# Reordering the attention step's tail on all engines: V transposes one step earlier, first two exponentials ahead of the context copy, weight splits and one rope multiply moved within the Vector stream

A Trainium2 kernel in raw Bass, reviewed for correctness before it was run.

## The reference

~~~python
import numpy as np
import jax
import jax.numpy as jnp
def _softmax(x, axis=-1):
    return jax.nn.softmax(x, axis=axis)
def _gelu(x):
    return jax.nn.gelu(x, approximate=True)
def _silu(x):
    return jax.nn.silu(x)
def _sigmoid(x):
    return jax.nn.sigmoid(x)
def _layernorm(x, axis=-1, eps=1e-05):
    m = jnp.mean(x, axis=axis, keepdims=True)
    v = jnp.var(x, axis=axis, keepdims=True)
    return (x - m) / jnp.sqrt(v + eps)
def _scatter_add(tgt, idx, src, axis=0):
    return tgt.at[idx].add(src)
def _segment_sum(src, seg, n):
    return jax.ops.segment_sum(src, seg, n)
kernel_name = 'mk_prb_d1_jaxref_r8_d83dfd'
def setup_inputs(seed: int=0):
    np.random.seed(seed)
    _w = jnp.asarray
    def _L0_attn_setup():
        import jax, jax.numpy as jnp
        import numpy as np
        H = 32
        G = 8
        D = 128
        HID = 512
        THETA = 10000.0
        def _rope(x, pos):
            half = D // 2
            inv_freq = 1.0 / THETA ** (jnp.arange(0, half, dtype=jnp.float32) / half)
            ang = pos[:, None].astype(jnp.float32) * inv_freq[None, :]
            cos = jnp.cos(ang)[None, None]
            sin = jnp.sin(ang)[None, None]
            x1, x2 = (x[..., :half], x[..., half:])
            return jnp.concatenate([x1 * cos - x2 * sin, x1 * sin + x2 * cos], axis=-1)
        key = jax.random.key(seed)
        ks = jax.random.split(key, 9)
        s = 0.02
        return {'hidden_states': jax.random.normal(ks[0], (1, 256, HID), jnp.float32), 'Wq': jax.random.normal(ks[1], (HID, H * D), jnp.float32) * s, 'bq': jnp.zeros((H * D,), jnp.float32), 'Wk': jax.random.normal(ks[2], (HID, G * D), jnp.float32) * s, 'bk': jnp.zeros((G * D,), jnp.float32), 'Wv': jax.random.normal(ks[3], (HID, G * D), jnp.float32) * s, 'bv': jnp.zeros((G * D,), jnp.float32), 'Wo': jax.random.normal(ks[4], (H * D, HID), jnp.float32) * s, 'bo': jnp.zeros((HID,), jnp.float32)}
    _L0_attn_in = _L0_attn_setup()
    def _L0_ffn_setup():
        import jax, jax.numpy as jnp
        import numpy as np
        ALPHA = 32
        R = 16
        SCALING = ALPHA / R
        key = jax.random.key(seed)
        k1, k2, k3, k4 = jax.random.split(key, 4)
        B_, S, D = (4, 256, 512)
        H, r, O = (8, R, 512)
        x = jax.random.normal(k1, (B_, S, D), dtype=jnp.float32)
        A = jax.random.normal(k2, (H, r, D), dtype=jnp.float32) * 0.02
        Bm = jax.random.normal(k3, (H, O, r), dtype=jnp.float32) * 0.02
        Wr = jax.random.normal(k4, (H, D), dtype=jnp.float32) * 0.02
        br = jnp.zeros((H,), dtype=jnp.float32)
        return {'x': x, 'A': A, 'B': Bm, 'Wr': Wr, 'br': br}
    _L0_ffn_in = _L0_ffn_setup()
    _d = {'L0_attn_hidden_states': _L0_attn_in['hidden_states'], 'L0_attn_Wq': _L0_attn_in['Wq'], 'L0_attn_bq': _L0_attn_in['bq'], 'L0_attn_Wk': _L0_attn_in['Wk'], 'L0_attn_bk': _L0_attn_in['bk'], 'L0_attn_Wv': _L0_attn_in['Wv'], 'L0_attn_bv': _L0_attn_in['bv'], 'L0_attn_Wo': _L0_attn_in['Wo'], 'L0_attn_bo': _L0_attn_in['bo'], 'L0_ffn_A': _L0_ffn_in['A'], 'L0_ffn_B': _L0_ffn_in['B'], 'L0_ffn_Wr': _L0_ffn_in['Wr'], 'L0_ffn_br': _L0_ffn_in['br']}
    _x0 = _d['L0_attn_hidden_states']
    _d['L0_attn_hidden_states'] = jax.random.normal(jax.random.fold_in(jax.random.key(seed), 1), (1, 1024, 512), dtype=_x0.dtype)
    del _x0
    return _d
def reference(L0_attn_hidden_states, L0_attn_Wq, L0_attn_bq, L0_attn_Wk, L0_attn_bk, L0_attn_Wv, L0_attn_bv, L0_attn_Wo, L0_attn_bo, L0_ffn_A, L0_ffn_B, L0_ffn_Wr, L0_ffn_br):
    def _L0_attn_ref(hidden_states, Wq, bq, Wk, bk, Wv, bv, Wo, bo):
        import jax, jax.numpy as jnp
        import numpy as np
        H = 32
        G = 8
        D = 128
        HID = 512
        THETA = 10000.0
        def _rope(x, pos):
            half = D // 2
            inv_freq = 1.0 / THETA ** (jnp.arange(0, half, dtype=jnp.float32) / half)
            ang = pos[:, None].astype(jnp.float32) * inv_freq[None, :]
            cos = jnp.cos(ang)[None, None]
            sin = jnp.sin(ang)[None, None]
            x1, x2 = (x[..., :half], x[..., half:])
            return jnp.concatenate([x1 * cos - x2 * sin, x1 * sin + x2 * cos], axis=-1)
        B, S, _ = hidden_states.shape
        R = H // G
        q = hidden_states @ Wq + bq
        k = hidden_states @ Wk + bk
        v = hidden_states @ Wv + bv
        q = q.reshape(B, S, H, D).transpose(0, 2, 1, 3)
        k = k.reshape(B, S, G, D).transpose(0, 2, 1, 3)
        v = v.reshape(B, S, G, D).transpose(0, 2, 1, 3)
        pos = jnp.arange(S)
        q = _rope(q, pos)
        k = _rope(k, pos)
        qg = q.reshape(B, G, R, S, D)
        scores = jnp.einsum('bgrsd,bgtd->bgrst', qg, k) / jnp.sqrt(jnp.float32(D))
        causal = jnp.tril(jnp.ones((S, S), dtype=bool))
        scores = jnp.where(causal[None, None, None], scores, jnp.finfo(scores.dtype).min)
        probs = jax.nn.softmax(scores, axis=-1)
        ctx = jnp.einsum('bgrst,bgtd->bgrsd', probs, v)
        ctx = ctx.reshape(B, H, S, D).transpose(0, 2, 1, 3).reshape(B, S, H * D)
        return ctx @ Wo + bo
    def _L0_ffn_ref(x, A, B, Wr, br):
        import jax, jax.numpy as jnp
        import numpy as np
        ALPHA = 32
        R = 16
        SCALING = ALPHA / R
        H = A.shape[0]
        router_logits = jnp.einsum('bsd,hd->bsh', x, Wr) + br
        scores = H * jax.nn.softmax(router_logits, axis=-1)
        low = jnp.einsum('bsd,hrd->bshr', x, A)
        out = jnp.einsum('bshr,hor,bsh->bso', low, B, scores)
        return SCALING * out
    x = L0_attn_hidden_states
    xn = _layernorm(x, axis=-1)
    x = x + _L0_attn_ref(xn, L0_attn_Wq, L0_attn_bq, L0_attn_Wk, L0_attn_bk, L0_attn_Wv, L0_attn_bv, L0_attn_Wo, L0_attn_bo) + _L0_ffn_ref(xn, L0_ffn_A, L0_ffn_B, L0_ffn_Wr, L0_ffn_br)
    return x
_drawn_inputs = setup_inputs
def setup_inputs(seed=0):
    import zlib
    import numpy as np
    out = dict(_drawn_inputs(seed))
    spreads = {'L0_attn_bq': (0.0, 0.8),
     'L0_attn_bk': (0.0, 0.8),
     'L0_attn_bv': (0.0, 0.1),
     'L0_attn_bo': (0.0, 0.1),
     'L0_ffn_br': (0.0, 0.1)}
    factors = {'L0_attn_Wq': 6.127, 'L0_attn_Wk': 5.973}
    for name, (base, spread) in spreads.items():
        noise = np.random.default_rng([zlib.crc32(name.encode()), seed]).standard_normal(out[name].shape)
        drawn = base * np.exp(spread * noise) if base else spread * noise
        out[name] = jnp.asarray(drawn.astype(out[name].dtype))
    for name, factor in factors.items():
        out[name] = (out[name] * factor).astype(out[name].dtype)
    return out
~~~

## The kernel before

This version passed the check below.

Parts that the change does not touch are left out, as marked.

~~~python
from contextlib import ExitStack
import numpy as np
import concourse.bass as bass
from concourse import mybir
F32 = mybir.dt.float32
F32R = mybir.dt.float32r
ALU = mybir.AluOpType
ACT = mybir.ActivationFunctionType
AX = mybir.AxisListType
P = 128
S, HID = 1024, 512
H, G, D = 32, 8, 128
R = H // G
E, RANK = 8, 16
ER = E * RANK
KT = HID // P
NT = S // P
HALF = S // 2
BLOCKS = NT * (NT + 1) // 2
EPS = 1e-5
ROOT_SCALE = float(D) ** -0.25
FFN_SCALE = 2.0 * E
MASKED = -1e30
UNITS = 2 + R
K_UNIT, V_UNIT, Q_UNIT = 0, 1, 2
PAIR = 2
PASSES = G // PAIR
STEPS = PAIR * NT
PT_SLOTS = 3
PRE_TURNS = NT + 1
V_TURN = 6
V_TURN_STEPS = (2, 6)
SPLIT_UNITS = {2: (0, 1), 3: (2, 3), 4: (4, 5)}
SPLIT_WO = {4: 0, 5: 1, 6: 2, 7: 3}
def gap_job(ls, gap, final=False):
    gl, i = divmod(ls, NT)
    k, part = {(0, "A"): (0, 0), (0, "B"): (0, 1), (0, "C"): (1, 0),
               (1, "A"): (1, 1), (1, "B"): (2, 0), (1, "C"): (2, 1)}[i % 2, gap]
    c, unit = divmod(3 * (i // 2) + k, UNITS)
    job = (gl + c, 1 - c, unit)
    return None if final and job[0] >= PAIR else (job, part)
def ended_job(ls, gap, final=False):
    found = gap_job(ls, gap, final)
    return found[0] if found and found[1] == 1 else None
def job_index(it, gl, c, unit):
    return it * (2 * UNITS * PAIR) + 2 * UNITS * gl + UNITS * c + unit
def rope_index(it, gl, c, unit):
    return it * (2 * (UNITS - 1) * PAIR) + 2 * (UNITS - 1) * gl + (UNITS - 1) * c + max(0, unit - 1)
def v_index(it, gl, c):
    return it * (2 * PAIR) + 2 * gl + c
def turn_local(ls, t, final):
    gl, i = divmod(ls, NT)
    in_final = final and gl == PAIR - 1
    return gl * (BLOCKS + 2) + i * (i + 1) // 2 + t + (i >= V_TURN_STEPS[0]) + (i >= V_TURN_STEPS[1] and not in_final)
def x_turn(n):
    return n + (n >= V_TURN)
def block_local(ls, t):
    gl, i = divmod(ls, NT)
    return gl * BLOCKS + i * (i + 1) // 2 + t
def half_slot(gl, c):
    return 2 if c else gl % 2
def score_base(i):
    return P if i == NT // 2 else 0
def score_parts(i):
    half = NT // 2
    if i < half:
        return [(0, max(2, i + 1))]
    cut = half - (i == half)
    return [(0, cut), (cut, i + 1)]
def key_blocks(t, gl, first, end):
    half = NT // 2
    blocks = t.rearrange("p s (b t) -> p (s b) t", t=P)
    places = [half_slot(gl, j // half) * half + j % half for j in range(first, end)]
    step = places[1] - places[0]
    return blocks[:, places[0]:places[-1] + 1:step, :]
def build(nc, x, wq, wk, wv, wo, biases, bo, cos_t, sin_t, aw, b_t, br, out):
    x_v = x.rearrange("a (n p) d -> p (a n) d", p=P)
    out_v = out.rearrange("a (n p) d -> p (a n) d", p=P)
    w_v = {K_UNIT: wk.rearrange("(k p) n -> p k n", p=P),
           V_UNIT: wv.rearrange("(k p) n -> p k n", p=P),
           Q_UNIT: wq.rearrange("(k p) n -> p k n", p=P)}
    aw_v = aw.rearrange("(k p) n -> p k n", p=P)
    with ExitStack() as ctx:
        def sb(name, shape, dt=F32):
            return ctx.enter_context(nc.sbuf_tensor(name, shape, dt))
        def ps(name, shape):
            return ctx.enter_context(nc.psum_tensor(name, shape, F32))
        def sem(name):
            return ctx.enter_context(nc.semaphore(name))
# ... lines 90 to 92 left out
        kT_lo = sb("kT_lo", [P, 3, HALF], F32R)
        v_hi = sb("v_hi", [P, 3, HALF // P, D], F32R)
        v_lo = sb("v_lo", [P, 3, HALF // P, D], F32R)
        qT_hi = sb("qT_hi", [P, R, S], F32R)
        qT_lo = sb("qT_lo", [P, R, S], F32R)
# ... lines 98 to 137 left out
        score_ps = [ps("score0", [P, S]), ps("score1", [P, S])]
        turn_ps = [ps("turn0", [P, HID]), ps("turn1", [P, HID])]
        ctx_ps = ps("ctx", [P, HID])
        proj_ps = ps("proj", [P, HALF])
# ... lines 142 to 150 left out
        scored = sem("scored")
        projected = sem("projected")
        block_summed = sem("block_summed")
        out_projected = sem("out_projected")
        gated_in = sem("gated_in")
        low_turned = sem("low_turned")
        ffn_out = sem("ffn_out")
        turn_hi = sem("turn_hi")
        exps = sem("exps")
        v_taken = sem("v_taken")
        swapped = sem("swapped")
        ctx_hi_done = sem("ctx_hi_done")
# ... lines 163 to 165 left out
        lowT_done = sem("lowT_done")
        turn_lo = sem("turn_lo")
        masked = sem("masked")
        max_done = sem("max_done")
# ... lines 170 to 187 left out
        def split_dst(gl, c, unit):
            if unit == K_UNIT:
                return kT_hi[:, half_slot(gl, c), :], kT_lo[:, half_slot(gl, c), :]
            h = unit - Q_UNIT
            return qT_hi[:, h, c * HALF:(c + 1) * HALF], qT_lo[:, h, c * HALF:(c + 1) * HALF]
        @block.sync
        def _(sp):
            def load_unit(g, u):
                view = w_v[min(u, Q_UNIT)]
                col = g * (R * D) + (u - Q_UNIT) * D if u >= Q_UNIT else g * D
                sp.dma_start(w_stage[:, u % 2], view[:, :, bass.ds(col, D)]).then_inc(w_loaded[u % 2], 16)
            def load_wo(g, h):
# ... lines 200 to 219 left out
            def one_pass(it, final):
                for gl in range(PAIR):
                    if final and gl == PAIR - 1:
                        break
                    for u in range(UNITS):
# ... lines 225 to 237 left out
        def _(pool):
# ... lines 239 to 248 left out
            def rope(it, gl, c, unit, times_sin=True):
# ... lines 250 to 262 left out
                pool.tensor_tensor(lo, straight[:, b], hi.bitcast(F32), ALU.subtract).then_inc(roped, 1)
            def set_biases(g, slot):
                pool.tensor_copy(bias_now[:, slot:slot + 1, :], bias_all[:, bass.ds(g, 1), :]).then_inc(biases_set, 1)
            pool.memset(ident[:], 0.0).then_inc(const_step, 1)
            pool.memset(mask[:], 0.0).then_inc(const_step, 1)
# ... lines 268 to 281 left out
            for n, u in enumerate((K_UNIT, *range(Q_UNIT, UNITS))):
                rope(0, 0, 0, u, times_sin=False)
                if 4 + n < NT:
                    add_bo(4 + n)
            rope(0, *ended_job(0, "B"))
            def one_pass(it, final):
                for ls in range(STEPS):
                    gl, i = divmod(ls, NT)
                    in_final = final and gl == PAIR - 1
                    job = ended_job(ls, "C", final)
                    if job and job[2] != V_UNIT:
                        rope(it, *job)
                    if not in_final:
                        for u in SPLIT_UNITS.get(i, ()):
                            split_unit(it, gl + 1, u)
                        if i == 1:
                            set_biases(it * PAIR + gl + 1, (gl + 1) % 2)
                        if i in SPLIT_WO:
                            split_wo(it, gl + 1, SPLIT_WO[i])
                    if final and ls == STEPS - 1:
                        break
                    for gap in "AB":
                        job = ended_job(ls + 1, gap, final)
                        if job and job[2] != V_UNIT:
                            rope(it, *job)
            with pool.Fori(0, PASSES - 1) as it:
# ... lines 308 to 310 left out
        def _(act):
            def take_job(it, gl, c, unit, parts=(0, 1)):
                if 0 in parts:
                    act.wait_ge(projected, job_index(it, gl, c, unit) + 1)
                bias = bias_now[:, gl % 2, unit:unit + 1]
                if unit == V_UNIT:
                    act.activation(vT[:, :], proj_ps[:, :], ACT.Identity, bias=bias).then_inc(v_taken, 1)
                    return
                n = rope_index(it, gl, c, unit)
                b = rope_index(0, gl, c, unit) % 2
                if 0 in parts and not (isinstance(n, int) and n < 2):
                    act.wait_ge(rope_summed, n - 1)
                m = D // 2
                for part in parts:
                    to, frm = (slice(0, m), slice(m, D)) if part == 0 else (slice(m, D), slice(0, m))
                    act.activation(rot[to, b, :], proj_ps[frm, :], ACT.Identity, bias=bias[frm]).then_inc(swapped, 1)
            def exp_head(it, ls, h):
                n = it * (STEPS * R) + ls * R + h
                w = (ls % NT + 1) * P
                act.wait_ge(max_done, n + 1)
                b = score_base(ls % NT)
                act.activation(probs[:, h, 0:w], score_ps[h % 2][:, b:b + w], ACT.Exp, bias=neg_max[:, h:h + 1],
                               accum_out=row_sum[:, h:h + 1]).then_inc(exps, 1)
            def v_turn_hi(it, ls, final):
                u = turn_local(ls, 0, final) - 1
                gl, i = divmod(ls, NT)
                slot = half_slot(gl + (i == V_TURN_STEPS[1]), i == V_TURN_STEPS[0])
                act.wait_ge(turned, it * (PAIR * (BLOCKS + 2)) + PRE_TURNS + u + 1)
                act.activation(v_hi[:, slot].rearrange("p b d -> p (b d)"), turn_ps[(PRE_TURNS + u) % 2][:, :],
                               ACT.Copy).then_inc(turn_hi, 1)
            act.dma_start(aw_sb[:], aw_v).then_inc(aw_loaded, 16)
            act.dma_start(bias_all[:], biases).then_inc(bias_loaded, 16)
# ... lines 343 to 350 left out
            def take_x(n):
                u = x_turn(n)
                act.wait_ge(turned, u + 1)
                if n >= 2:
                    act.wait_ge(gated_in, n - 1)
                src = turn_ps[u % 2][:, :].rearrange("p (k t) -> p k t", k=KT)
                act.activation(xT_f[:, n % 2], src, ACT.Copy).then_inc(xT_f_done, 1)
                act.activation(xT_hi[:, :, n * P:(n + 1) * P], src, ACT.Copy).then_inc(turn_hi, 1)
            take_std(0)
            for n in range(4):
                take_x(n)
            take_std(1)
            act.wait_ge(biases_set, 1)
            take_job(0, 0, 0, K_UNIT)
            take_x(4)
            take_job(0, 0, 0, V_UNIT)
            take_x(5)
            take_job(0, 0, 0, Q_UNIT)
            act.wait_ge(turned, V_TURN + 1)
            act.activation(v_hi[:, 0].rearrange("p b d -> p (b d)"), turn_ps[V_TURN % 2][:, :],
                           ACT.Copy).then_inc(turn_hi, 1)
            take_x(6)
            take_job(0, 0, 0, Q_UNIT + 1)
            take_x(7)
            take_job(0, 0, 0, Q_UNIT + 2)
            act.wait_ge(gate_step, 3)
            act.activation(logits[:], logits[:], ACT.Exp).then_inc(gate_exp, 1)
            take_job(0, 0, 0, Q_UNIT + 3)
            for b in range(2):
                act.wait_ge(low_turned, b + 1)
                act.activation(lowT[:, b * 4:(b + 1) * 4, :].rearrange("p n t -> p (n t)"), score_ps[b][:, HID:S],
                               ACT.Copy).then_inc(lowT_done, 1)
            for h in range(R):
                exp_head(0, 0, h)
            take_job(0, *ended_job(0, "B"))
            def one_pass(it, final):
                for ls in range(STEPS):
                    gl, i = divmod(ls, NT)
                    in_final = final and gl == PAIR - 1
                    if i in V_TURN_STEPS and not (in_final and i == V_TURN_STEPS[1]):
                        v_turn_hi(it, ls, final)
                    job = ended_job(ls, "C", final)
                    for t in range(i + 1):
                        u, p = turn_local(ls, t, final), block_local(ls, t)
                        act.wait_ge(turned, it * (PAIR * (BLOCKS + 2)) + PRE_TURNS + u + 1)
                        act.wait_ge(block_summed, it * (PAIR * BLOCKS) + p + 1)
                        act.activation(pT_hi[:, p % PT_SLOTS, :], turn_ps[(PRE_TURNS + u) % 2][:, :],
                                       ACT.Copy).then_inc(turn_hi, 1)
                        if job and t == min(i, 2):
                            take_job(it, *job, parts=(0,))
                        if job and t == min(i, 3) and job[2] != V_UNIT:
                            take_job(it, *job, parts=(1,))
                    act.wait_ge(block_summed, it * (PAIR * BLOCKS) + block_local(ls, i) + 1 + PT_SLOTS)
                    act.activation(ctx_hi[:], ctx_ps[:, :], ACT.Copy).then_inc(ctx_hi_done, 1)
                    if final and ls == STEPS - 1:
                        break
                    exp_head(it, ls + 1, 0)
                    exp_head(it, ls + 1, 1)
                    job = ended_job(ls + 1, "A", final)
                    if job:
                        take_job(it, *job)
                    exp_head(it, ls + 1, 2)
                    exp_head(it, ls + 1, 3)
                    job = ended_job(ls + 1, "B", final)
                    if job:
                        if job[2] == K_UNIT:
                            act.wait_ge(biases_set, it * PAIR + job[0] + 1)
                        take_job(it, *job)
            with act.Fori(0, PASSES - 1) as it:
                one_pass(it, False)
            one_pass(PASSES - 1, True)
        @block.vector
        def _(dve):
            def lo_part(out_lo, src_ps, hi):
                return dve.tensor_tensor(out_lo, src_ps, hi.bitcast(F32), ALU.subtract)
            def times_cos(it, gl, c, unit):
                n = rope_index(it, gl, c, unit)
                b = rope_index(0, gl, c, unit) % 2
                dve.wait_ge(swapped, (n + 1) * 2)
                if not (isinstance(n, int) and n < 2):
                    dve.wait_ge(roped, n - 1)
                dve.scalar_tensor_tensor(straight[:, b], proj_ps[:, :], bias_now[:, gl % 2, unit:unit + 1],
                                         cos_sb[:, c * HALF:(c + 1) * HALF], ALU.add, ALU.mult)\
                    .then_inc(cos_done, 1)
            def row_max(it, ls, h):
                n = it * (STEPS * R) + ls * R + h
                w = (ls % NT + 1) * P
                dve.wait_ge(scored, n + 1)
                o = score_ps[h % 2][:, score_base(ls % NT):score_base(ls % NT) + w]
                dve.tensor_tensor(o[:, w - P:w], o[:, w - P:w], mask[:], ALU.add).then_inc(masked, 1)
                dve.wait_ge(masked, n + 1)
                dve.tensor_reduce(neg_max[:, h:h + 1], o, AX.X, ALU.max, negate=True).then_inc(max_done, 1)
            def normalise(it, ls, h):
                n = it * (STEPS * R) + ls * R + h
                w = (ls % NT + 1) * P
                dve.wait_ge(exps, n + 1)
                dve.reciprocal(row_inv[:, h:h + 1], row_sum[:, h:h + 1]).then_inc(inv_done, 1)
                dve.wait_ge(inv_done, n + 1)
                dve.tensor_scalar(probs[:, h, 0:w], probs[:, h, 0:w], row_inv[:, h:h + 1], None, ALU.mult)\
                    .then_inc(probs_done, 1)
            def score_part(it, ls, final=False, ctx_step=False):
                row_max(it, ls, 0)
                if ctx_step:
                    dve.wait_ge(ctx_hi_done, it * STEPS + ls)
                    lo_part(ctx_lo[:], ctx_ps[:, :], ctx_hi[:]).then_inc(ctx_lo_done, 1)
                row_max(it, ls, 1)
                normalise(it, ls, 0)
                normalise(it, ls, 1)
                row_max(it, ls, 2)
                job = ended_job(ls, "A", final)
                if job and job[2] != V_UNIT:
                    times_cos(it, *job)
                row_max(it, ls, 3)
                normalise(it, ls, 2)
                normalise(it, ls, 3)
                job = ended_job(ls, "B", final)
                if job and job[2] != V_UNIT:
                    times_cos(it, *job)
            def unit_hi(it, gl, u):
                dve.wait_ge(w_loaded[u % 2], (it * (UNITS * PAIR // 2) + UNITS // 2 * gl + u // 2 + 1) * 16)
                dve.tensor_copy(w_hi[:, u], w_stage[:, u % 2]).then_inc(w_hi_done, 1)
            def rows_hi(it, gl, h):
                dve.wait_ge(wo_loaded[h % 2], (it * (R * PAIR // 2) + R // 2 * gl + h // 2 + 1) * 16)
                dve.tensor_copy(wo_hi[:, gl % 2, h, :], wo_stage[:, h % 2, :]).then_inc(wo_hi_done, 1)
            def stats_of(c):
                tiles = slice(c * NT // 2, (c + 1) * NT // 2)
                dve.wait_ge(x_loaded[c], 16)
                for n in range(c * NT // 2, (c + 1) * NT // 2):
                    dve.bn_stats(stats[:, n, :], acc[:, n, :]).then_inc(stats_done, 1)
                for n in range(c * NT // 2, (c + 1) * NT // 2):
                    dve.wait_ge(stats_done, n + 1)
                    dve.bn_aggr(mean_var[:, n, :], stats[:, n, :]).then_inc(mean_done, 1)
                dve.wait_ge(mean_done, (c + 1) * NT // 2)
                dve.tensor_scalar(std[:, tiles], mean_var[:, tiles, 1], EPS, None, ALU.add).then_inc(var_done, 1)
                dve.wait_ge(std_done, c + 1)
                dve.reciprocal(rstd[:, tiles], std[:, tiles]).then_inc(rstd_done, 1)
                dve.wait_ge(rstd_done, c + 1)
            def normal_x(n):
                if n >= 2:
                    dve.wait_ge(turned, x_turn(n - 2) + 1)
                dve.tensor_scalar(xn[:, n % 2], acc[:, n, :], mean_var[:, n, 0:1], rstd[:, n:n + 1],
                                  ALU.subtract, ALU.mult).then_inc(xn_done, 1)
            def x_lo(n):
                u = x_turn(n)
                dve.wait_ge(turn_hi, u + 1)
                lo_part(xT_lo[:, :, n * P:(n + 1) * P],
                        turn_ps[u % 2][:, :].rearrange("p (k t) -> p k t", k=KT),
                        xT_hi[:, :, n * P:(n + 1) * P]).then_inc(turn_lo, 1)
            def take_low(n):
                dve.wait_ge(gated_in, n + 1)
                dve.tensor_copy(logits[:, n, :], score_ps[n % 2][:, ER:ER + E]).then_inc(low_read, 1)
                dve.tensor_copy(low[:, n, :], score_ps[n % 2][:, 0:ER]).then_inc(low_read, 1)
            def first_unit(u):
                unit_hi(0, 0, u)
                dve.wait_ge(w_hi_done, u + 1)
                dve.tensor_tensor(w_lo[:, u], w_stage[:, u % 2], w_hi[:, u].bitcast(F32),
                                  ALU.subtract).then_inc(w_split, 1)
            def first_rows(h):
                rows_hi(0, 0, h)
                dve.wait_ge(wo_hi_done, h + 1)
                dve.tensor_tensor(wo_lo[:, 0, h, :], wo_stage[:, h % 2, :], wo_hi[:, 0, h, :].bitcast(F32),
                                  ALU.subtract).then_inc(wo_split, 1)
            def first_rope(unit):
                times_cos(0, 0, 0, unit)
                b = rope_index(0, 0, 0, unit) % 2
                dve.tensor_tensor(rot[:, b], rot[:, b], sin_sb[:, 0:HALF], ALU.mult).then_inc(sin_done, 1)
# ... lines 517 to 545 left out
            first_rope(Q_UNIT)
            dve.wait_ge(turn_hi, V_TURN + 1)
            lo_part(v_lo[:, 0].rearrange("p b d -> p (b d)"), turn_ps[V_TURN % 2][:, :],
                    v_hi[:, 0].rearrange("p b d -> p (b d)")).then_inc(turn_lo, 1)
            take_low(4)
            x_lo(6)
# ... lines 552 to 561 left out
            dve.wait_ge(br_loaded, 16)
            dve.tensor_tensor(logits[:], logits[:], br_sb[:, None, :].to_broadcast([P, NT, E]), ALU.add)\
                .then_inc(gate_step, 1)
            dve.wait_ge(gate_step, 1)
            dve.tensor_reduce(gate_neg[:], logits[:], AX.X, ALU.max).then_inc(gate_step, 1)
            dve.wait_ge(gate_step, 2)
            dve.tensor_tensor(logits[:], logits[:], gate_neg[:, :, None].to_broadcast([P, NT, E]), ALU.subtract)\
                .then_inc(gate_step, 1)
            dve.wait_ge(gate_exp, 1)
# ... lines 571 to 573 left out
            dve.wait_ge(gate_step, 5)
            dve.tensor_scalar(gate_inv[:], gate_inv[:], FFN_SCALE, None, ALU.mult).then_inc(gate_step, 1)
            dve.wait_ge(gate_step, 6)
            dve.tensor_tensor(logits[:], logits[:], gate_inv[:, :, None].to_broadcast([P, NT, E]), ALU.mult)\
                .then_inc(gate_step, 1)
            dve.wait_ge(gate_step, 7)
            low_e = low.rearrange("p n (e r) -> p (n e) r", e=E)
            dve.tensor_tensor(low_e, low_e,
                              logits[:].rearrange("p n e -> p (n e)")[:, :, None].to_broadcast([P, NT * E, RANK]),
                              ALU.mult).then_inc(gate_step, 1)
            def add_ffn(n):
                dve.wait_ge(ffn_out, n + 1)
                dve.wait_ge(bo_added, n + 1)
                dve.tensor_tensor(acc[:, n, :], ffn_ps[n % 3], acc[:, n, :], ALU.add).then_inc(acc_added, 1)
            first_rope(Q_UNIT + 3)
            dve.wait_ge(consts_done, 2)
            row_max(0, 0, 0)
            add_ffn(0)
            add_ffn(1)
            row_max(0, 0, 1)
            normalise(0, 0, 0)
            normalise(0, 0, 1)
            add_ffn(2)
            add_ffn(3)
            row_max(0, 0, 2)
            add_ffn(4)
            add_ffn(5)
            row_max(0, 0, 3)
            normalise(0, 0, 2)
            add_ffn(6)
            add_ffn(7)
            normalise(0, 0, 3)
            times_cos(0, *ended_job(0, "B"))
            first_rows(2)
            first_rows(3)
            def one_pass(it, final):
                for ls in range(STEPS):
                    gl, i = divmod(ls, NT)
                    in_final = final and gl == PAIR - 1
                    if not in_final:
                        for u in SPLIT_UNITS.get(i, ()):
                            dve.wait_ge(projected, job_index(it, gl, 1, u) + 1)
                            unit_hi(it, gl + 1, u)
                        if i in SPLIT_WO:
                            dve.wait_ge(out_projected, it * STEPS + ls)
                            rows_hi(it, gl + 1, SPLIT_WO[i])
                    if i in V_TURN_STEPS and not (in_final and i == V_TURN_STEPS[1]):
                        u = turn_local(ls, 0, final) - 1
                        slot = half_slot(gl + (i == V_TURN_STEPS[1]), i == V_TURN_STEPS[0])
                        dve.wait_ge(turn_hi, it * (PAIR * (BLOCKS + 2)) + PRE_TURNS + u + 1)
                        lo_part(v_lo[:, slot].rearrange("p b d -> p (b d)"), turn_ps[(PRE_TURNS + u) % 2][:, :],
                                v_hi[:, slot].rearrange("p b d -> p (b d)")).then_inc(turn_lo, 1)
                    job = ended_job(ls, "C", final)
                    for t in range(i + 1):
                        u, p = turn_local(ls, t, final), block_local(ls, t)
                        dve.wait_ge(turn_hi, it * (PAIR * (BLOCKS + 2)) + PRE_TURNS + u + 1)
                        lo_part(pT_lo[:, p % PT_SLOTS, :], turn_ps[(PRE_TURNS + u) % 2][:, :],
                                pT_hi[:, p % PT_SLOTS, :]).then_inc(turn_lo, 1)
                        if job and t == min(i, 4) and job[2] != V_UNIT:
                            times_cos(it, *job)
                    if final and ls == STEPS - 1:
                        dve.wait_ge(ctx_hi_done, it * STEPS + ls + 1)
                        lo_part(ctx_lo[:], ctx_ps[:, :], ctx_hi[:]).then_inc(ctx_lo_done, 1)
                    else:
                        score_part(it, ls + 1, final, ctx_step=True)
                    dve.wait_ge(out_projected, it * STEPS + ls + 1)
                    dve.tensor_tensor(acc[:, i, :], ctx_ps[:, :], acc[:, i, :], ALU.add).then_inc(acc_added, 1)
            with dve.Fori(0, PASSES - 1) as it:
                one_pass(it, False)
            one_pass(PASSES - 1, True)
        @block.tensor
        def _(pe):
            def three(out, pairs):
                n = len(pairs)
                for j, (a_hi, a_lo, b_hi, b_lo) in enumerate(pairs):
                    pe.matmul(out, a_hi, b_hi, start=(j == 0), stop=False)
                    pe.matmul(out, a_hi, b_lo, start=False, stop=False)
                    last = pe.matmul(out, a_lo, b_hi, start=False, stop=(j == n - 1))
                return last
            def project(it, job, part):
                gl, c, unit = job
                if part == 0:
                    if unit == V_UNIT + 1:
                        pe.wait_ge(v_taken, v_index(it, gl, c) + 1)
                    elif not (isinstance(it, int) and it == 0 and gl == 0 and c == 0 and unit == 0):
                        pe.wait_ge(cos_done, rope_index(it, gl, c, unit) + (unit == V_UNIT))
                    if c == 0:
                        pe.wait_ge(w_split, it * (UNITS * PAIR) + UNITS * gl + unit + 1)
                cols = slice(c * HALF, (c + 1) * HALF)
                for k in (range(KT // 2) if part == 0 else range(KT // 2, KT)):
                    pe.matmul(proj_ps[:, :], w_hi[:, unit, k, :], xT_hi[:, k, cols], start=(k == 0), stop=False)
                    pe.matmul(proj_ps[:, :], w_hi[:, unit, k, :], xT_lo[:, k, cols], start=False, stop=False)
                    last = pe.matmul(proj_ps[:, :], w_lo[:, unit, k, :], xT_hi[:, k, cols],
                                     start=False, stop=(k == KT - 1))
                if part == 1:
                    last.then_inc(projected, 1)
            def fill(it, ls, gap, final=False):
                found = gap_job(ls, gap, final)
                if found:
                    project(it, *found)
            def score(it, ls, h):
                gl, i = divmod(ls, NT)
                n = it * (STEPS * R) + ls * R + h
                if not (isinstance(n, int) and n < 2):
                    pe.wait_ge(exps, n - 1)
                if i % (NT // 2) == 0:
# ... lines 680 to 689 left out
                last.then_inc(scored, 1)
            def turn_v(u):
                for b in range(HALF // P):
                    last = pe.transpose(turn_ps[u % 2][:, b * P:(b + 1) * P], vT[:, b * P:(b + 1) * P], ident[:])
                last.then_inc(turned, 1)
            pe.wait_ge(consts_done, 1)
# ... lines 696 to 704 left out
            def turn_x(n):
                u = x_turn(n)
                pe.wait_ge(xn_done, n + 1)
                if u >= 2:
                    pe.wait_ge(turn_lo, u - 1)
                for k in range(KT):
                    last = pe.transpose(turn_ps[u % 2][:, k * P:(k + 1) * P], xn[:, n % 2, k * P:(k + 1) * P],
                                        ident[:])
                    if n == 0 and k < PT_SLOTS:
                        last.then_inc(block_summed, 1)
                last.then_inc(turned, 1)
# ... lines 716 to 723 left out
            turn_x(3)
            pe.wait_ge(turn_lo, 4)
            first_job(K_UNIT)
            gate_in(2)
            turn_x(4)
            first_job(V_UNIT)
            gate_in(3)
            turn_x(5)
            first_job(Q_UNIT)
            pe.wait_ge(v_taken, 1)
            pe.wait_ge(turn_lo, V_TURN - 1)
            turn_v(V_TURN)
            gate_in(4)
            turn_x(6)
# ... lines 738 to 750 left out
                if n == 0:
                    pe.wait_ge(bt_loaded, 16)
                    pe.wait_ge(lowT_done, 1)
                if n == 2:
                    pe.wait_ge(lowT_done, 2)
                if n >= 3:
                    pe.wait_ge(acc_added, n - 2)
                pe.matmul(ffn_ps[n % 3], lowT[:, n, :], bt_sb, start=True, stop=True).then_inc(ffn_out, 1)
            score(0, 0, 0)
            ffn(0)
            ffn(1)
            score(0, 0, 1)
            pe.wait_ge(turn_lo, PRE_TURNS)
            fill(0, 0, "A")
            ffn(2)
            ffn(3)
            score(0, 0, 2)
            ffn(4)
            ffn(5)
            score(0, 0, 3)
            ffn(6)
            ffn(7)
            fill(0, 0, "B")
            def one_pass(it, final):
                for ls in range(STEPS):
                    gl, i = divmod(ls, NT)
                    in_final = final and gl == PAIR - 1
                    turns = it * (PAIR * (BLOCKS + 2)) + PRE_TURNS
                    if i in V_TURN_STEPS and not (in_final and i == V_TURN_STEPS[1]):
                        u = turn_local(ls, 0, final) - 1
                        pe.wait_ge(turn_lo, turns + u - 1)
                        pe.wait_ge(v_taken, v_index(it, gl + (i == V_TURN_STEPS[1]), i == V_TURN_STEPS[0]) + 1)
                        turn_v(PRE_TURNS + u)
                    def turn(t):
                        u = turn_local(ls, t, final)
                        pe.wait_ge(turn_lo, turns + u - 1)
                        for h in range(R):
                            last = pe.transpose(turn_ps[(PRE_TURNS + u) % 2][:, h * P:(h + 1) * P],
                                                probs[:, h, t * P:(t + 1) * P], ident[:])
                        last.then_inc(turned, 1)
                    pe.wait_ge(probs_done, it * (STEPS * R) + ls * R + R)
                    turn(0)
                    if i >= 1:
                        turn(1)
                    fill(it, ls, "C", final)
                    last_step = final and ls == STEPS - 1
                    for t in range(i + 1):
                        if t == i and not last_step:
                            score(it, ls + 1, 0)
                        if t + 2 <= i:
                            turn(t + 2)
                        u, p = turn_local(ls, t, final), block_local(ls, t)
                        if t == 0:
                            pe.wait_ge(acc_added, it * STEPS + NT + ls)
                        pe.wait_ge(turn_lo, turns + u + 1)
                        slot, b = half_slot(gl, t // (NT // 2)), t % (NT // 2)
                        pe.matmul(ctx_ps[:, :], v_hi[:, slot, b, :], pT_hi[:, p % PT_SLOTS, :],
                                  start=(t == 0), stop=False)
                        pe.matmul(ctx_ps[:, :], v_lo[:, slot, b, :], pT_hi[:, p % PT_SLOTS, :],
                                  start=False, stop=False)
                        last = pe.matmul(ctx_ps[:, :], v_hi[:, slot, b, :], pT_lo[:, p % PT_SLOTS, :],
                                         start=False, stop=(t == i))
                        last.then_inc(block_summed, 1)
                    if not last_step:
                        score(it, ls + 1, 1)
                        fill(it, ls + 1, "A", final)
                        score(it, ls + 1, 2)
                        score(it, ls + 1, 3)
                        if i % 2 == 1:
                            fill(it, ls + 1, "B", final)
                    pe.wait_ge(ctx_lo_done, it * STEPS + ls + 1)
                    if i == 0:
                        pe.wait_ge(wo_split, it * (R * PAIR) + R * gl + R)
                    three(ctx_ps[:, :], [(ctx_hi[:, h * P:(h + 1) * P], ctx_lo[:, h * P:(h + 1) * P],
                                          wo_hi[:, gl % 2, h, :], wo_lo[:, gl % 2, h, :])
                                         for h in range(R)]).then_inc(out_projected, 1)
                    if i % 2 == 0:
                        fill(it, ls + 1, "B", final)
            with pe.Fori(0, PASSES - 1) as it:
                one_pass(it, False)
            one_pass(PASSES - 1, True)
def rope_tables():
    half = D // 2
    inv = (1.0 / np.float32(10000.0) ** (np.arange(half, dtype=np.float32) / np.float32(half))).astype(np.float32)
    ang = (np.arange(S, dtype=np.float32)[None, :] * inv[:, None]).astype(np.float32).astype(np.float64)
    cos, sin = ((ROOT_SCALE * f(ang)).astype(np.float32) for f in (np.cos, np.sin))
    return np.concatenate([cos, cos]), np.concatenate([-sin, sin])
def kernel(**inputs):
    import numpy as _np
    import concourse.bacc as _bacc
    from concourse import mybir as _mybir
    from concourse.bass_utils import run_bass_kernel_spmd as _run
    nc = _bacc.Bacc("TRN2", target_bir_lowering=False, num_devices=1, dynamic_dma_scratch_size=1024)
    a = {k[3:]: _np.asarray(v) for k, v in inputs.items()}
    cos_t, sin_t = rope_tables()
    per_group = [a["attn_bk"].reshape(G, 1, D), a["attn_bv"].reshape(G, 1, D), a["attn_bq"].reshape(G, R, D)]
    arrays = {
# ... lines 848 to 856 left out
    args = [nc.dram_tensor(k, v.shape, _mybir.dt.from_np(v.dtype), kind="ExternalInput").ap()
            for k, v in arrays.items()]
    out = nc.dram_tensor("out", (1, S, HID), _mybir.dt.float32, kind="ExternalOutput").ap()
    build(nc, *args, out)
    r = _run(nc, [arrays], core_ids=[0])
    return r.results[0]["out"]
~~~

## The change

The change shortens the dependency chain at the end of each attention step. The first two exponentials of the next step now run before the Scalar engine copies the context out of PSUM, and the Vector engine takes the second row maximum before the context's low part. The V transposes move from the head of steps 2 and 6 to the tail of the steps before 1 and 5. Next-group weight rounding moves behind the second probability block, and the gap-B cosine multiply moves behind the output accumulation, so work that nothing urgent needs no longer delays the Tensor engine.

~~~diff
--- before.py
+++ after.py
@@ -28,9 +28,9 @@
 STEPS = PAIR * NT
 PT_SLOTS = 3
 PRE_TURNS = NT + 1
 V_TURN = 6
-V_TURN_STEPS = (2, 6)
+V_TURN_STEPS = (1, 5)
 SPLIT_UNITS = {2: (0, 1), 3: (2, 3), 4: (4, 5)}
 SPLIT_WO = {4: 0, 5: 1, 6: 2, 7: 3}
 def gap_job(ls, gap, final=False):
     gl, i = divmod(ls, NT)
@@ -41,8 +41,11 @@
     return None if final and job[0] >= PAIR else (job, part)
 def ended_job(ls, gap, final=False):
     found = gap_job(ls, gap, final)
     return found[0] if found and found[1] == 1 else None
+def v_turns_ahead(ls, final):
+    gl, i = divmod(ls, NT)
+    return i == V_TURN_STEPS[0] or (i == V_TURN_STEPS[1] and not (final and gl == PAIR - 1))
 def job_index(it, gl, c, unit):
     return it * (2 * UNITS * PAIR) + 2 * UNITS * gl + UNITS * c + unit
 def rope_index(it, gl, c, unit):
     return it * (2 * (UNITS - 1) * PAIR) + 2 * (UNITS - 1) * gl + (UNITS - 1) * c + max(0, unit - 1)
@@ -386,10 +389,8 @@
             def one_pass(it, final):
                 for ls in range(STEPS):
                     gl, i = divmod(ls, NT)
                     in_final = final and gl == PAIR - 1
-                    if i in V_TURN_STEPS and not (in_final and i == V_TURN_STEPS[1]):
-                        v_turn_hi(it, ls, final)
                     job = ended_job(ls, "C", final)
                     for t in range(i + 1):
                         u, p = turn_local(ls, t, final), block_local(ls, t)
                         act.wait_ge(turned, it * (PAIR * (BLOCKS + 2)) + PRE_TURNS + u + 1)
@@ -399,19 +400,23 @@
                         if job and t == min(i, 2):
                             take_job(it, *job, parts=(0,))
                         if job and t == min(i, 3) and job[2] != V_UNIT:
                             take_job(it, *job, parts=(1,))
+                    last_step = final and ls == STEPS - 1
+                    if not last_step:
+                        exp_head(it, ls + 1, 0)
+                        exp_head(it, ls + 1, 1)
                     act.wait_ge(block_summed, it * (PAIR * BLOCKS) + block_local(ls, i) + 1 + PT_SLOTS)
                     act.activation(ctx_hi[:], ctx_ps[:, :], ACT.Copy).then_inc(ctx_hi_done, 1)
-                    if final and ls == STEPS - 1:
+                    if last_step:
                         break
-                    exp_head(it, ls + 1, 0)
-                    exp_head(it, ls + 1, 1)
                     job = ended_job(ls + 1, "A", final)
                     if job:
                         take_job(it, *job)
                     exp_head(it, ls + 1, 2)
                     exp_head(it, ls + 1, 3)
+                    if v_turns_ahead(ls + 1, final):
+                        v_turn_hi(it, ls + 1, final)
                     job = ended_job(ls + 1, "B", final)
                     if job:
                         if job[2] == K_UNIT:
                             act.wait_ge(biases_set, it * PAIR + job[0] + 1)
@@ -449,12 +454,12 @@
                 dve.tensor_scalar(probs[:, h, 0:w], probs[:, h, 0:w], row_inv[:, h:h + 1], None, ALU.mult)\
                     .then_inc(probs_done, 1)
             def score_part(it, ls, final=False, ctx_step=False):
                 row_max(it, ls, 0)
+                row_max(it, ls, 1)
                 if ctx_step:
                     dve.wait_ge(ctx_hi_done, it * STEPS + ls)
                     lo_part(ctx_lo[:], ctx_ps[:, :], ctx_hi[:]).then_inc(ctx_lo_done, 1)
-                row_max(it, ls, 1)
                 normalise(it, ls, 0)
                 normalise(it, ls, 1)
                 row_max(it, ls, 2)
                 job = ended_job(ls, "A", final)
@@ -462,11 +467,8 @@
                     times_cos(it, *job)
                 row_max(it, ls, 3)
                 normalise(it, ls, 2)
                 normalise(it, ls, 3)
-                job = ended_job(ls, "B", final)
-                if job and job[2] != V_UNIT:
-                    times_cos(it, *job)
             def unit_hi(it, gl, u):
                 dve.wait_ge(w_loaded[u % 2], (it * (UNITS * PAIR // 2) + UNITS // 2 * gl + u // 2 + 1) * 16)
                 dve.tensor_copy(w_hi[:, u], w_stage[:, u % 2]).then_inc(w_hi_done, 1)
             def rows_hi(it, gl, h):
@@ -605,40 +607,49 @@
             normalise(0, 0, 3)
             times_cos(0, *ended_job(0, "B"))
             first_rows(2)
             first_rows(3)
+            def v_turn_lo(it, ls, final):
+                u = turn_local(ls, 0, final) - 1
+                gl, i = divmod(ls, NT)
+                slot = half_slot(gl + (i == V_TURN_STEPS[1]), i == V_TURN_STEPS[0])
+                dve.wait_ge(turn_hi, it * (PAIR * (BLOCKS + 2)) + PRE_TURNS + u + 1)
+                lo_part(v_lo[:, slot].rearrange("p b d -> p (b d)"), turn_ps[(PRE_TURNS + u) % 2][:, :],
+                        v_hi[:, slot].rearrange("p b d -> p (b d)")).then_inc(turn_lo, 1)
+            def next_weights(it, ls):
+                gl, i = divmod(ls, NT)
+                for u in SPLIT_UNITS.get(i, ()):
+                    dve.wait_ge(projected, job_index(it, gl, 1, u) + 1)
+                    unit_hi(it, gl + 1, u)
+                if i in SPLIT_WO:
+                    dve.wait_ge(out_projected, it * STEPS + ls)
+                    rows_hi(it, gl + 1, SPLIT_WO[i])
             def one_pass(it, final):
                 for ls in range(STEPS):
                     gl, i = divmod(ls, NT)
                     in_final = final and gl == PAIR - 1
-                    if not in_final:
-                        for u in SPLIT_UNITS.get(i, ()):
-                            dve.wait_ge(projected, job_index(it, gl, 1, u) + 1)
-                            unit_hi(it, gl + 1, u)
-                        if i in SPLIT_WO:
-                            dve.wait_ge(out_projected, it * STEPS + ls)
-                            rows_hi(it, gl + 1, SPLIT_WO[i])
-                    if i in V_TURN_STEPS and not (in_final and i == V_TURN_STEPS[1]):
-                        u = turn_local(ls, 0, final) - 1
-                        slot = half_slot(gl + (i == V_TURN_STEPS[1]), i == V_TURN_STEPS[0])
-                        dve.wait_ge(turn_hi, it * (PAIR * (BLOCKS + 2)) + PRE_TURNS + u + 1)
-                        lo_part(v_lo[:, slot].rearrange("p b d -> p (b d)"), turn_ps[(PRE_TURNS + u) % 2][:, :],
-                                v_hi[:, slot].rearrange("p b d -> p (b d)")).then_inc(turn_lo, 1)
                     job = ended_job(ls, "C", final)
                     for t in range(i + 1):
                         u, p = turn_local(ls, t, final), block_local(ls, t)
                         dve.wait_ge(turn_hi, it * (PAIR * (BLOCKS + 2)) + PRE_TURNS + u + 1)
                         lo_part(pT_lo[:, p % PT_SLOTS, :], turn_ps[(PRE_TURNS + u) % 2][:, :],
                                 pT_hi[:, p % PT_SLOTS, :]).then_inc(turn_lo, 1)
+                        if t == 1 and not in_final:
+                            next_weights(it, ls)
                         if job and t == min(i, 4) and job[2] != V_UNIT:
                             times_cos(it, *job)
                     if final and ls == STEPS - 1:
                         dve.wait_ge(ctx_hi_done, it * STEPS + ls + 1)
                         lo_part(ctx_lo[:], ctx_ps[:, :], ctx_hi[:]).then_inc(ctx_lo_done, 1)
                     else:
                         score_part(it, ls + 1, final, ctx_step=True)
+                        if v_turns_ahead(ls + 1, final):
+                            v_turn_lo(it, ls + 1, final)
                     dve.wait_ge(out_projected, it * STEPS + ls + 1)
                     dve.tensor_tensor(acc[:, i, :], ctx_ps[:, :], acc[:, i, :], ALU.add).then_inc(acc_added, 1)
+                    job = None if final and ls == STEPS - 1 else ended_job(ls + 1, "B", final)
+                    if job and job[2] != V_UNIT:
+                        times_cos(it, *job)
             with dve.Fori(0, PASSES - 1) as it:
                 one_pass(it, False)
             one_pass(PASSES - 1, True)
         @block.tensor
@@ -775,13 +786,8 @@
                 for ls in range(STEPS):
                     gl, i = divmod(ls, NT)
                     in_final = final and gl == PAIR - 1
                     turns = it * (PAIR * (BLOCKS + 2)) + PRE_TURNS
-                    if i in V_TURN_STEPS and not (in_final and i == V_TURN_STEPS[1]):
-                        u = turn_local(ls, 0, final) - 1
-                        pe.wait_ge(turn_lo, turns + u - 1)
-                        pe.wait_ge(v_taken, v_index(it, gl + (i == V_TURN_STEPS[1]), i == V_TURN_STEPS[0]) + 1)
-                        turn_v(PRE_TURNS + u)
                     def turn(t):
                         u = turn_local(ls, t, final)
                         pe.wait_ge(turn_lo, turns + u - 1)
                         for h in range(R):
@@ -815,8 +821,15 @@
                         score(it, ls + 1, 1)
                         fill(it, ls + 1, "A", final)
                         score(it, ls + 1, 2)
                         score(it, ls + 1, 3)
+                        if v_turns_ahead(ls + 1, final):
+                            ahead_gl, ahead_i = divmod(ls + 1, NT)
+                            second = ahead_i == V_TURN_STEPS[1]
+                            u = turn_local(ls + 1, 0, final) - 1
+                            pe.wait_ge(v_taken, v_index(it, ahead_gl + second, not second) + 1)
+                            pe.wait_ge(turn_lo, turns + u - 1)
+                            turn_v(PRE_TURNS + u)
                         if i % 2 == 1:
                             fill(it, ls + 1, "B", final)
                     pe.wait_ge(ctx_lo_done, it * STEPS + ls + 1)
                     if i == 0:
~~~

## The check

The check is the build for the chip, then a run in the instruction-level simulator with its race detector on. The run must end, and the outputs must be finite and agree with the reference within bounds. The ways it can end:

A. it passes
B. a data race: two accesses to the same memory (SBUF, PSUM or DRAM) that nothing orders, a PSUM bank conflict among them
C. a semaphore race: a wait that different increments can meet, or an increment or clear that is not ordered with a wait and can change what the wait sees
D. deadlock or hang: instructions wait on each other for ever, whether the build finds the cycle, the simulator stops, or the run times out
E. NaN or inf turns up in an output or on the way
F. wrong values: finite, but they differ from the reference by more than the check allows
G. a read of memory that was never written or still holds another tile's data, or an access out of bounds
H. the build refuses the kernel: no space, an operand or instruction that the hardware rules do not allow, or a check of the builder such as low-precision accumulation
I. the chip stops the program with an error

## The review, before the run

**Turn numbering and `turn_ps`.** PE, ACT and DVE must visit turns in one order.
- With `V_TURN_STEPS = (1, 5)`, step i=0 uses u = 38gl. The V turn is `turn_local(ls + 1, 0, final) - 1` = 38gl+1, and step 1 starts at 38gl+2.
- Step 4 uses 11..15, V takes 16, and step 5 starts at 17. Step 7 ends at 37 and the next group starts at 38.
- In the last group of the final pass, the second V turn is missing both from the count and from `v_turns_ahead`.
- All three engines run it after step ls's blocks and before those of ls+1.
- `pe.wait_ge(turn_lo, turns + u - 1)` demands that turn U-2, the last user of that bank, is finished. For it=0, gl=0 that is U=10 with a wait for 9, which the prologue's nine turns supply. A pass adds 76 turns, so parity is fixed.

**V operands.** The V job ends at gap A of steps 1 and 5, in the tail just before the new turn.
- `v_taken` is awaited at 4it+2gl+2 for the second half and 4it+2(gl+1)+1 for the next group's first half. These match ACT's order of increments.
- The step-0 tail writes slot 2. Its last readers were step 7 of the previous group, already issued on PE before `turn_v`.
- The step-4 tail writes slot (gl+1)%2, which group gl never reads.
- ACT overwrites `vT` only after it has waited on `turned` for its previous transpose.

**Early exponentials.** `exp_head(it, ls + 1, 0)` now precedes the final `block_summed` wait.
- It overwrites `probs`, but ACT has already waited `turned` for t = i, so every transpose of step ls has finished reading.
- `row_sum` and `neg_max` are covered by `max_done`, which follows `normalise(ls, h)` on DVE, and by the `exps` wait.
- `score_ps` reuse still waits for `exps` at n-1.

**Cycle through the tail.** This place deserves the least trust.
- `ctx_hi` now depends on exps 0 and 1, hence on row maxima 0 and 1, hence on scores 0 and 1.
- PE issues score 0 before the last context block and score 1 right after it. Both precede `ctx_lo_done`, and their `exps` waits name the previous step's heads 2 and 3.
- DVE takes both maxima before waiting on `ctx_hi_done`.
- ACT then takes V, runs exps 2 and 3, and reaches `v_turn_hi`. PE issues scores 2 and 3, then `turn_v`. DVE finishes the heads, then `v_turn_lo`.
- PE never waits for `v_turn_lo` before `three`, so no cycle closes.

**Gap-B cosine after `acc_added`.** A B job ends only when ls+1 is even.
- PE's B projection is then issued before `ctx_lo_done`, and ACT's take does not wait for the accumulation.
- PE's next wait on `cos_done` is at gap C of ls+1, and DVE runs the multiply before that step's blocks.
- Pool may sit in the B rope longer. It has already done that step's `split_wo` and `split_unit`, so the `wo_split` wait at i=0 and the `w_split` waits can be met.
- `roped` at n-1 names ropes that Pool reaches earlier.
- The prologue keeps its own call for ls=0, and the last final step yields `None`.

**Weight rounding at t == 1.** All listed steps have i ≥ 2, so it always runs.
- Units are split at steps 2, 3 and 4. Their first uses are the tail of 3, gap C of 4, the tails of 4 and 5, gap C of 6 and the tail of 6.
- The old readers are ordered by `projected`, and `wo_hi`'s by `out_projected`.
- Blocks 0 and 1 need nothing from the new weights.

**Context bank.** ACT reads, then DVE reads after `ctx_hi_done`, then PE writes after `ctx_lo_done`. `acc_added` at 16it+8+ls guards the next step. The Trainium skill's PSUM page treats two engines in one bank and quadrant as a collision; no such pair is left unordered here.

**Build and numerics.** Shapes, dtypes, allocation and arithmetic are unchanged. Each semaphore keeps its producer and its total. The hidden Pool and SP lines were not visible, which leaves a little doubt.

Chances: A 92%, B 2%, C 1%, D 3%, E 0.3%, F 0.7%, G 0.5%, H 0.4%, I 0.1%.

Forecast: A.

## The result

The version passed the check.

## Which parts matter

Each of these was run through the same check:

- the change without its part at lines 613 to 632 (from `if not in_final:`) of the kernel before: failed with a data race ("RaceCondition: Single-core race (core 0) / WRITE(v_lo) without proper synchronization with prior op WRITE(v_lo) which is DVE instruction #135, but this WRITE is only synchronized with DVE instructions through #133. / Prior Instruction I-2702 : DVE TensorTensor wait:S[turn_hi]>=R[DVE_tmp_2699] out=[dt.float32r@v_lo_set+1024:[[1536, 128], [1, 512]]] in=[dt.float32@turn0_set:[[512, 128], [1, 512]], dt.float32@v_hi_set+1024:[[1536, 128], [1, 512]]] op=AluOpType.subtract  update:S[turn_lo]++1")
- the change without its part at lines 639 to 819 (from `dve.wait_ge(out_projected, it * STEPS + ls + 1)`) of the kernel before: deadlocked ("DeadlockException: Deadlock detected! / simulate(): machine quiescent with 22 timeline(s) still parked — deadlock: /   core 0 I-1036: parked on DeviceAcquire { device: Engine { engine: Activation, component: WAIT_STAGE }, role: OTHER, parts: DeviceParts { mask: 65535, mode: 0 } }")

## Why

The pass of the whole version decides the outcome. The two part-left-out runs bear on the V-turn moves. The other orderings below come from reading the code.

**One turn sequence on three engines.** `turn_ps` alternates between two banks, so PE, ACT and DVE must count the same turns.
- In the first trip, nine turns come from the prologue and step 0 uses u = 0.
- The V turn is `turn_local(ls + 1, 0, final) - 1` = 1, and step 1 uses u = 2 and 3.
- The V turn is turn 10 overall. `pe.wait_ge(turn_lo, turns + u - 1)` asks for 9, which the prologue supplies.
- All three engines test the same `v_turns_ahead`, so the turn dropped in the last group is dropped everywhere.

**Run with the old DVE head kept (lines 613 to 632).** That version has `v_turn_lo` in the tail of one step and the old V `lo_part` at the head of the next.
- Both write the same slot of `v_lo` after waiting for the same `turn_hi` value. Nothing orders the second write behind the first.
- The detector reports WRITE(v_lo) against WRITE(v_lo). The prior output is at `v_lo_set+1024`. A slot is 512 elements, so this is slot 2, the one filled by the turn at `V_TURN_STEPS[0]`.

**Run without lines 639 to 819.** Neither `v_turn_lo` nor the gap-B cosine is on DVE, and `turn_v` is back at the head of the step on PE. The message names only a parked Activation wait stage. Counting from the code for the first trip gives the cycle:
- `turn_lo` is 9 after the prologue, 10 after step 0 and 12 after step 1's two blocks.
- In step 1 at t = 1, PE issues `score(it, ls + 1, 0)`. It then waits at `pe.wait_ge(turn_lo, turns + u + 1)`, which is 9 + 3 + 1 = 13. `score(it, ls + 1, 1)` comes after that loop.
- DVE finishes step 1's blocks and enters `score_part` for step 2. `row_max(it, ls, 1)` waits on `scored` for head 1, and no further `turn_lo` comes before it.
- PE therefore waits for a DVE increment that was removed, and DVE waits for a score behind PE's wait. The first gap-B cosine missing inside the loop belongs to step 2, so it falls later.

**Exponentials before `ctx_hi`.** ACT now needs `max_done` for heads 0 and 1 before it copies the context.
- DVE matches this by running `row_max(it, ls, 1)` before `dve.wait_ge(ctx_hi_done, it * STEPS + ls)`.
- PE issues scores 0 and 1 before `pe.wait_ge(ctx_lo_done, it * STEPS + ls + 1)`.
- Had the second `row_max` stayed behind the `ctx_hi_done` wait, ACT would have waited for `max_done` ahead of the copy that DVE was waiting for. That is a deadlock (not run).
- The early write to `probs` is safe because ACT has already waited on `turned` for t = i.

**Gap-B cosine after `acc_added`.** A B job ends only when ls + 1 is even. PE then runs `fill(it, ls + 1, "B", final)` before its `ctx_lo_done` wait. PE's next wait on `cos_done` is at gap C of step ls + 1; Pool's rope lines are partly left out, so its own wait is not shown.

**Weights at t == 1.** Every listed step has i ≥ 2, so the loop reaches t = 1 and the call runs wherever `not in_final` holds. The units awaited through `projected` finished in earlier steps or tails.

The evidence does not settle whether the early exponentials, the cosine move or the weight move would each pass alone. The second run removes three pieces at once, so it does not show which is needed. Pool's side of the rope is partly left out.

## On a chip

No run on a chip is shown. By the code, the score, turn, context and projection tensors fill all eight PSUM banks without sharing one, and cross-engine reuse goes through semaphores. The Trainium skill's PSUM page says that two engines meeting in one bank and quadrant raise an error and spoil data, so the new overlaps still rest on those waits holding under real timing.

## The review in hindsight

The forecast was right. Two steps decided it. The first was the turn count (V turn u = 38gl + 1, wait for 9 against nine prologue turns, identical order on three engines). The second was the walk round the tail, which showed that both row maxima and both scores come before the `ctx_hi_done` and `ctx_lo_done` waits.

The two part-left-out runs agree with the first: one repeats the V low part and races, the other drops it and leaves `turn_lo` one short. The review gave the tail cycle the least trust; no shown run isolates that place, so its care there is neither confirmed nor refuted beyond the pass itself.

One phrase is loose. "already issued on PE before `turn_v`" gives issue order for the last readers of slot 2. What orders the overwrite is ACT's `block_summed` wait before it copied that step 7's context, and again its wait on `turned`, raised by the later transpose, together with PE completing matmuls in program order. The conclusion stands.

## What to carry to other kernels

When a producer step is moved along several engine streams, move its part on every engine and recount the shared semaphore with real numbers: one part done twice raced here, and the run that lacked that part (with two other pieces) deadlocked, by the count one short. Off the Tensor engine, two writes by the same engine to the same bytes also need an explicit drain between them or a wait that depends on the first write's completion; here DVE waited on `out_projected` and `turn_hi` in between, and neither depended on it. When an instruction is moved ahead of a wait, list what it needs on the other engines and check that each of those comes before that engine's matching wait.
